# A change to a kernel

A Trainium2 kernel in raw Bass. Each change is traced through the code before it is run; then its result is given, and at the end why.

## The inputs

From the reference program:

~~~python
kernel_name = 'mk_flamingo_gated_d2_seqx_r8_5a30d8'
~~~

The reference program's inputs, by name, type and shape:

~~~text
x: float32 [4, 256, 256]
ctx_2048: float32 [4, 256, 256]
g_xattn: float32 [2]
g_ffn: float32 [2]
L0_xattn_Wq: float32 [256, 256]
L0_xattn_bq: float32 [256]
L0_xattn_Wkv: float32 [256, 512]
L0_xattn_bkv: float32 [512]
L0_xattn_Wp: float32 [256, 256]
L0_xattn_bp: float32 [256]
L0_ffn_router_weight: float32 [32, 256]
L0_ffn_e_bias: float32 [32]
L0_ffn_Wg: float32 [32, 176, 256]
L0_ffn_Wu: float32 [32, 176, 256]
L0_ffn_Wd: float32 [32, 256, 176]
L0_ffn_sWg: float32 [352, 256]
L0_ffn_sWu: float32 [352, 256]
L0_ffn_sWd: float32 [256, 352]
L1_ffn_gate_w: float32 [256, 32]
L1_ffn_wg: float32 [32, 256, 96]
L1_ffn_wu: float32 [32, 256, 96]
L1_ffn_wd: float32 [32, 96, 256]
L1_ffn_sg: float32 [256, 192]
L1_ffn_su: float32 [256, 192]
L1_ffn_sd: float32 [192, 256]
~~~

## The kernel

This version passes the check below. Parts that the changes do not touch are left out, as marked.

~~~python
from contextlib import ExitStack
import concourse.bass as bass
from concourse import mybir
F32 = mybir.dt.float32
F16 = mybir.dt.float16
BF16 = mybir.dt.bfloat16
I32 = mybir.dt.int32
U32 = mybir.dt.uint32
ALU = mybir.AluOpType
ACT = mybir.ActivationFunctionType
AX = mybir.AxisListType
P = 128
T = 1024
NT = T // P
D = 256
KD = D // P
BANK = 512
NH = T // BANK
HEADS0, HD0 = 16, 16
# ... lines 20 to 22 left out
assert PAIRS * HD0 == P and set(zip(Q_PARTS, K_PARTS)) == {(i, j) for i in range(3) for j in range(3)} - {(2, 2)}
# ... lines 24 to 28 left out
TH = NT // 2
# ... lines 30 to 50 left out
        self.engine, self.done, self.count = engine, done, 0
# ... lines 52 to 55 left out
def build(nc, a):
    ctx = ExitStack()
    with ctx:
# ... lines 59 to 62 left out
        psum = ctx.enter_context(nc.psum_tensor("psum", [P, 8, BANK], F32))
        def bank(b, n=1):
            return psum[:, b:b + n, :].rearrange("p b n -> p (b n)")
# ... lines 66 to 73 left out
        oT = sb("oT", [P, KD, T])
        wp = sb("wp", [P, KD, D])
# ... lines 76 to 86 left out
        osb_v = sb("osb_v", [P, 2 * TH * D])
        osb = osb_v[:, 0:TH * D].rearrange("p (t d) -> p t d", t=TH)
        v16 = osb_v[:, TH * D:].bitcast(F16).rearrange("p (t d) -> p t d", t=NT)
        a1pT = (oT[:, :, :].rearrange("p k t -> p (k t)").rearrange("p (j k m) -> p j k m", j=PER_TILE, k=2),
# ... lines 91 to 129 left out
        both = sb("both", [P, IDX, 2, EXPERTS])
# ... lines 131 to 138 left out
        before = sb("before", [P, P])
        ones = sb("ones", [P, P])
# ... lines 141 to 149 left out
        at = {"k": 0, "q": 0}
# ... lines 151 to 158 left out
        k_rows = in_stack("q", NT * HEADS0 * K_SLOTS * HD0, BF16).rearrange("p (x r d) -> p x r d", r=K_SLOTS, d=HD0)
# ... lines 160 to 174 left out
        q_rows = sb("q_rows", [P, NT * HEADS0, PAIRS, HD0], BF16, attention0)
        attention0.close()
        W = sb("W", [P, 44 * 2 * D])
        dn = [v[0:88, i * 2 * D:(i + 1) * 2 * D].rearrange("p (c n) -> p c n", c=2)
              for v in (oT[:, :, :].rearrange("p k t -> p (k t)"), osb_v[:, :]) for i in range(XS_RING // 2)]
# ... lines 180 to 198 left out
        ld = {n: sem("ld_" + n) for n in ("x", "ctxT", "ctok", "wkv", "wq", "wp", "rw", "b", "g")}
# ... lines 200 to 231 left out
        def over_dims(v):
            return v.unsqueeze(2).to_broadcast([P, NT * HEADS0, HD0])
        def q_turned(t, first, n):
            return qstack[:, t // TH, first:first + n, t % TH * P:(t % TH + 1) * P]
        def stack_out(copy, i):
            ps = bank16(4 + i % 4, BF16)
            if i < HEADS0:
                return copy(kstack[:, i, :], ps)
            return copy(q_turned(0, (i - HEADS0) * 8, 8), ps.rearrange("p (h n) -> p h n", h=8))
        def q_tile_turned(pe, ps, t, first, n):
            for i in range(n):
                last = pe.transpose(ps[:, i * P:(i + 1) * P],
                                    q_rows[:, t * HEADS0 + first + i, :, :].rearrange("p r d -> p (r d)"), identb[:, :])
            return last
        with nc.Block() as block:
            @block.sync
            def _(sp):
# ... lines 249 to 260 left out
                sp.dma_start(wp[:, :, :], a["Wp"].rearrange("(k p) n -> p k n", p=P)).then_inc(ld["wp"], 16)
# ... lines 262 to 267 left out
            def _(pool):
# ... lines 269 to 291 left out
                pool.memset(ones[:, :], 1.0)
# ... lines 293 to 303 left out
                pool.affine_select(out=before[:, :], in_=ones[:, :], compare_op=ALU.is_gt, fill=0.0, base=0,
                                   pattern=[[1, P]], channel_multiplier=-1)
            @block.scalar
            def _(act):
# ... lines 308 to 335 left out
                def stacks(first, last):
                    for i in range(first, last):
# ... lines 338 to 348 left out
            def _(dve):
# ... lines 350 to 354 left out
                def evacuate(u, banks, ps, sb_, bias_b):
                    dve.wait_ge(ps, u + 1)
# ... lines 357 to 371 left out
                def repeat(rows, slots, src, part=slice(0, NT * HEADS0)):
                    n, m = part.stop - part.start, len(slots)
                    return dve.tensor_copy(rows[:, part, slots.start:slots.stop, :],
                                           rows[:, part, src:src + 1, :].to_broadcast([P, n, m, HD0]))
# ... lines 376 to 397 left out
                def stacks(first, last):
                    for i in range(first, last):
# ... lines 400 to 402 left out
                quantize(HD0 ** -0.5)
                stacks(0, 10)
                rest(q_rows, 2)
                first, others = slice(0, HEADS0), slice(HEADS0, NT * HEADS0)
                repeat(q_rows, range(1, 3), 0, first)
# ... lines 408 to 412 left out
                repeat(q_rows, range(4, 6), 3, first)
                dve.wait_ge(c1["low"], 2)
                repeat(q_rows, range(7, 8), 6, first).then_inc(c1["rows"], 1)
# ... lines 416 to 422 left out
            def _(pe):
                def project_tokens(act_T, w, ps, banks, turned=None):
                    for u in range(NT // 2):
# ... lines 426 to 432 left out
                        last.then_inc(ps, 1)
# ... lines 434 to 456 left out
                def stack(i):
# ... lines 458 to 460 left out
                    if i < HEADS0:
                        flat = k_rows.rearrange("p (t h) r d -> p t h (r d)", h=HEADS0)
                        for t in range(NT):
                            at_ = slice(t * P, (t + 1) * P)
                            for side in range(2):
                                last = pe.transpose(into[side * P // 2:(side + 1) * P // 2, at_],
                                                    flat[:, t, i, side * HD0:side * HD0 + P // 2], identb[:, :])
# ... lines 468 to 477 left out
                pe.wait_ge(c1["vi"], KD)
                pe.wait_ge(c1["q_sb"], NT // 2)
                for c in range(KD):
                    for t in range(NT):
                        last = pe.transpose(bank16(2 + c, BF16)[:, t * P:(t + 1) * P],
                                            viT[:, c, t * P:(t + 1) * P], identb[:, :])
                    last.then_inc(c1["vt_ps"], 1)
                for i in range(8, HEADS0):
                    stack(i)
                pe.wait_ge(c1["v16"], KD)
                pe.wait_ge(c1["rows"], 2)
                for i in range(HEADS0, STACKS):
                    stack(i)
        UNITS, TILES = (176, 96), (44, 24)
        PART_ROWS, PARTS = (88, 96), (2, 1)
        SHARED = (3, 2)
        SUMMED_ON_PE = (1, 4, 7)
        GATE_SCALE = (2.5, 1.0)
# ... lines 496 to 502 stand in the diff
            for t in range(NT):
                units += [(layer, "shared", t, part) for part in range(SHARED[layer])]
            units += [(layer, "routed", b, 0) for b in range(BLOCKS[layer])]
        FIRST = (0, NT * SHARED[0] + BLOCKS[0])
        LAST = (FIRST[1], len(units))
        def routed(q):
            return units[q][1] == "routed"
        def block_no(q):
            layer, _, b, _ = units[q]
            return layer * BLOCKS[0] + b
        def unit_of_block(n):
            layer = n >= BLOCKS[0]
            return FIRST[layer] + NT * SHARED[layer] + n - layer * BLOCKS[0]
        def ends(q):
            layer, kind, _, part = units[q]
            return kind == "routed" or part == SHARED[layer] - 1
        def item(q):
# ... lines 520 to 546 left out
        c2 = {n: sem("c2_" + n) for n in ("max", "scores", "exp", "p16", "out_ps", "rden", "osb", "q_ps", "q")}
# ... lines 548 to 550 left out
        cp = {n: sem("cp_" + n) for n in (
            "o_ps", "o_sb", "y_ps", "x", "x_ps", "x_sb", "route_ps", "route_sb", "mask", "rank_ps", "ranked", "placed",
            "rep", "rep_ps", "tab")}
        scattered = [sem(f"scattered{i}") for i in range(2)]
        cw = {n: sem("cw_" + n) for n in ("shared", "gu1", "down1")}
        gu0 = [sem(f"cw_gu0_{i}") for i in range(2)]
        xs_in = [sem(f"xs_in{i}") for i in range(XS_RING)]
        dn_in = [sem(f"dn_in{i}") for i in range(XS_RING)]
        y_out = [sem(f"y_out{i}") for i in range(Y_RING)]
        y_in = [sem(f"y_in{i}") for i in range(NT)]
        cf = {n: sem("cf_" + n) for n in (
            "xT_ps", "xT_sb", "g_ps", "s", "h", "hT_ps", "hT_sb", "down", "y_ps", "y_sb", "x_sh", "idx", "half", "pe_sum", "sum")}
        cx = {n: sem("cx_" + n) for n in (
            "scores", "bias", "exp", "rs", "pT_ps", "pT_a", "pT_d", "out_ps", "inv", "out", "x")}
        stored = sem("stored")
        def pT_landed(s):
            return pT_in[s % PT_RING], 16 * (s // PT_RING + 1)
        def y2_landed(layer, t):
            return y_in[t], 16 * (layer + 1)
        def rows_of(layer, t):
# ... lines 571 to 576 stand in the diff
            return slice(t * P, (t + 1) * P)
        with nc.Block() as block:
            @block.sync
            def _(sp):
                def turn(s):
                    sp.wait_ge(c2["p16"], s + 1)
                    if s >= PT_RING:
                        sp.wait_ge(c2["out_ps"], s - PT_RING + 1)
                    sp.dma_start_transpose(pT[:, s % PT_RING, :, :], p16[:, s % P_RING, :]).then_inc(pT_in[s % PT_RING], 16)
                def tiles_in(layer, first, n, done):
                    src = wffn[layer][SHARED[layer] + first:SHARED[layer] + first + n, :, 0:2 * D]
                    at = slice(first * 2 * D, (first + n) * 2 * D)
                    sp.dma_start(W[:, at].rearrange("p (j n) -> p j n", j=n), src.rearrange("j p n -> p j n")).then_inc(done, 16)
                def shared_in(layer):
                    n = SHARED[layer]
                    sp.dma_start(sw[:, 0:n, :], wffn[layer][0:n].rearrange("j p n -> p j n")).then_inc(cw["shared"], 16)
                def table_of(layer, b):
                    n = min(IDX, BLOCKS[layer] - b)
# ... lines 595 to 628 left out
                    sp.dma_start(rows_of(layer, t)[:, 0:k * D], src).then_inc(y_in[t], 16)
                def layer_out(layer):
                    for slot in range(Y_RING):
                        sp.wait_ge(y_out[slot], all_scattered(layer, slot))
                loaded = 0
                for s in range(STEPS):
                    turn(s)
                    if s in SHARED_AT:
                        sp.wait_ge(c2["q_ps"], SHARED_AFTER)
                        part = SHARED_AT.index(s)
                        sp.dma_start(sw[:, part, :], wffn[0][part]).then_inc(cw["shared"], 16)
                    if s in W_AT:
                        sp.wait_ge(c2["scores"], STEPS // 2)
                        tiles_in(0, 16 + W_AT.index(s), 1, gu0[0])
                sp.wait_ge(c2["scores"], STEPS)
                for first in (0, 4, 8, 12, 24, 28, 32, 36, 40):
                    if first == 32:
                        sp.wait_ge(c2["out_ps"], STEPS)
# ... lines 647 to 653 stand in the diff
                    sums_in(0, t)
                shared_in(1)
                for first in range(0, TILES[1], 4):
                    tiles_in(1, first, 4, cw["gu1"])
                sp.wait_ge(cx["pT_ps"], 2 * PAIRS1)
                sp.wait_ge(cf["sum"], NT)
                down1 = wffn[1][SHARED[1]:, :, 2 * D:].rearrange("j (e r) n -> j r e n", r=ROWS)
                for r in range(ROWS):
                    sp.dma_start(dn1[r * TILES[1]:(r + 1) * TILES[1], :, :], down1[:, r, :, :]).then_inc(cw["down1"], 16)
                blocks_in(1)
                layer_out(1)
                o = a["out"].rearrange("(n p) d -> p n d", p=P)
                for t in range(NT):
                    sums_in(1, t)
                for u in range(NT // 2):
                    sp.wait_ge(cf["sum"], NT + 2 * u + 2)
                    sp.dma_start(o[:, UNIT[u], :], x[:, UNIT[u], :]).then_inc(stored, 16)
                sp.wait_ge(stored, 16 * (NT // 2))
            @block.tensor
            def _(pe):
                def scores(s):
                    t, head = step_at(s)
                    if t and head % 8 == 0:
                        pe.wait_ge(c2["q"], 2 * t - 1 + head // 8)
                    if s >= S_RING:
                        pe.wait_ge(c2["exp"], s - S_RING + 1)
                    for n in range(NH):
                        last = pe.matmul(bank(s_bank(s) + n), qstack[:, t // TH, head, t % TH * P:(t % TH + 1) * P],
                                         kstack[:, head, n * BANK:(n + 1) * BANK], start=True, stop=True)
# ... lines 683 to 692 stand in the diff
                        last = pe.matmul(out, unlift[:, :], v, start=False, stop=k == NT - 1)
                    last.then_inc(c2["out_ps"], 1)
                def q_transposed(j):
                    pe.wait_ge(c2["q"], j)
                    if j >= 10:
                        pe.wait_ge(cp["ranked"], j // 2 - 4)
                    q_tile_turned(pe, bank16(1, BF16), 1 + j // 2, j % 2 * 8, 8).then_inc(c2["q_ps"], 1)
                def o_transposed(u):
                    pe.wait_ge(c2["osb"], 2 * u + 2)
                    if u < 3:
                        pe.wait_ge(c2["q"], 10 + 2 * u)
                    if u == NT // 2 - 1:
                        pe.wait_ge(c2["exp"], STEPS)
                    elif u > 0:
                        pe.wait_ge(cp["ranked"], u)
                    ps = bank(post_bank(0, u))
                    for k in range(KD):
                        for i in range(2):
# ... lines 711 to 723 stand in the diff
                    if layer == 1:
                        pe.wait_ge(cp["ranked"], turn_no(1, u) - 1)
                    ps = bank(post_bank(layer, u))
                    for k in range(KD):
                        for i in range(2):
# ... lines 729 to 751 stand in the diff
                        pe.wait_ge(cx["pT_a"], PAIRS1)
                    nb = BLOCKS[layer]
                    for i in range(4):
                        last = pe.matmul(bank(7)[:, i * P:i * P + nb], rep[:, i, :], ident[:, 0:nb], start=True, stop=True)
                    last.then_inc(cp["rep_ps"], 1)
                def x_block_transposed(q):
                    layer, _, b, _ = units[q]
                    n = block_no(q)
                    slot = b % XS_RING
                    pe.wait_ge(xs_in[slot], 16 * ring_turn(layer, b, XS_RING))
                    if b == 0:
                        pe.wait_ge(cp["tab"], layer + 1)
                    if n >= 2:
                        pe.wait_ge(cf["xT_sb"], n - 1)
                    ps = bank((7, 0)[n % 2])
                    for k in range(KD):
                        last = pe.transpose(ps[:, k * P:(k + 1) * P], xs[:, slot, k * P:(k + 1) * P], ident[:, :])
                    last.then_inc(cf["xT_ps"], 1)
# ... lines 770 to 775 left out
                def gate_up(q):
# ... lines 777 to 781 left out
                    if kind == "shared":
                        pe.wait_ge(cw["shared"], 16 * (SHARED[0] + layer))
                        pe.wait_ge(cp["x_sb"], turn_no(layer, index // 2))
                        for k in range(KD):
                            last = pe.matmul(out, xT[:, k, tile_cols(index)], sw[:, part, k * D:(k + 1) * D],
# ... lines 787 to 801 left out
                def h_transposed(q):
# ... lines 803 to 805 left out
                    _, rows, parts = unit_shape(q)
                    for c in range(parts):
                        last = pe.transpose(bank(4)[0:rows, c * P:(c + 1) * P], h[:, q % 2, c * rows:(c + 1) * rows], ident[:, :])
                    last.then_inc(cf["hT_ps"], 1)
                def down(q):
# ... lines 811 to 815 left out
                    _, rows, parts = unit_shape(q)
# ... lines 817 to 819 left out
                    for c in range(parts):
# ... lines 821 to 826 left out
                        last = pe.matmul(out, hT[0:rows, q % 2, c * P:(c + 1) * P], w, start=part == 0 and c == 0,
                                         stop=ends(q) and c == parts - 1)
                    last.then_inc(cf["down"], 1)
                def ffn(layer, i):
                    first, end = FIRST[layer], LAST[layer]
                    q = first + i
# ... lines 833 to 838 left out
                    if first <= q - 1 < end:
                        h_transposed(q - 1)
                    if first <= q - 2 < end:
# ... lines 842 to 878 left out
                                             ctxT[:, k, t * P + j * HD1:t * P + (j + 1) * HD1],
                                             a1pT[t % 2][:, j, k, :], start=k == 0, stop=k == 1, skip_group_check=True)
                    pe.wait_ge(cx["rs"], 2 * t + 2)
                    for m in range(2):
                        for j in range(PER_TILE):
                            at = j % 2 * 2 + m
                            inverse = a1rs[:, (2 * t + j // 2) % A1_RING, at:at + 1]
                            last = pe.matmul(bank(0)[j * HD1:(j + 1) * HD1, D + m * P:D + (m + 1) * P],
                                             inverse.to_broadcast([P, HD1]), ident[:, :], start=True, stop=True,
                                             skip_group_check=True)
                    last.then_inc(cx["out_ps"], 1)
                of_block = {}
                for s in range(S_RING):
                    scores(s)
                for s in range(STEPS + LAG):
                    if s + S_RING < STEPS:
                        scores(s + S_RING)
                    w, at = divmod(s, 2 * HEADS0)
# ... lines 897 to 910 stand in the diff
                        attend(s - LAG)
                    if s == STEPS:
                        pe.wait_ge(c2["exp"], STEPS)
                    if s in (STEPS, STEPS + 1):
                        ffn(0, s - STEPS)
                for i in range(2, LAST[0] - FIRST[0] + 2):
# ... lines 917 to 923 stand in the diff
                        route(0, 3)
                    elif i == 9:
                        rank(0, 3)
                    elif i == 12:
                        spread(0)
                    ffn(0, i)
                for i in range(2 * NT + 7):
                    u, at = divmod(i - 8, 4)
                    if i < 2 * NT:
                        scores1(i)
                    if 2 <= i < 2 * NT + 2:
                        turn1(i - 2, 0)
                        turn1(i - 2, 1)
                    if 4 <= i < 2 * NT + 4 and i % 2 == 0:
                        attend1((i - 4) // 2)
                    if at == 0 and 0 <= u < NT // 2:
                        x_transposed(1, u)
                    elif at == 1 and 0 <= u < NT // 2:
                        route(1, u)
# ... lines 943 to 947 left out
                    if at == 2 and 0 <= u < NT // 2:
                        rank(1, u)
# ... lines 950 to 960 left out
            def _(act):
                def exp(s):
                    t, head = step_at(s)
                    act.wait_ge(c2["max"], s + 1)
                    if s >= 2:
                        act.wait_ge(c2["p16"], s - 1)
                    act.activation(e[:, s % 2, :], bank(s_bank(s), 2), ACT.Exp, bias=nmax[:, s % S_RING:s % S_RING + 1],
                                   accum_out=esum[:, t, head:head + 1]).then_inc(c2["exp"], 1)
                def o_out(u):
                    act.wait_ge(cp["o_ps"], u + 1)
                    for k in range(KD):
                        last = act.activation(oT[:, k, pair_cols(u)], bank(post_bank(0, u))[:, k * D:(k + 1) * D],
# ... lines 973 to 978 left out
                def route_out(layer, u):
                    act.wait_ge(cp["route_ps"], turn_no(layer, u))
# ... lines 981 to 1005 left out
                def ffn(layer, i):
                    first, end = FIRST[layer], LAST[layer]
                    q = first + i
# ... lines 1009 to 1014 left out
                    if first <= q - 2 < end and routed(q - 2):
# ... lines 1016 to 1021 left out
                    for u in range(2):
                        for m in range(2):
                            at = 2 * u + m
                            last = act.activation(a1p[:, n % A1_RING, u, m, :], bank(2 + 2 * (n % 2) + u)[:, m * D:(m + 1) * D],
                                                  ACT.Exp, bias=a1nb[:, n % A1_RING, at:at + 1],
                                                  accum_out=a1sum[:, n % A1_RING, at:at + 1])
                    last.then_inc(cx["exp"], 1)
                def inverse_out1(t):
                    act.wait_ge(cx["out_ps"], t + 1)
                    act.activation(inv1[:, :], bank(0)[:, D:2 * D], ACT.Copy, scale=tgate[:, 1:2]).then_inc(cx["inv"], 1)
                def turned1(n):
                    t = n // 2
                    act.wait_ge(cx["pT_ps"], 2 * n + 2)
                    if t >= 2:
                        act.wait_ge(cx["out_ps"], t - 1)
                    act.activation(a1pT[t % 2][:, n % 2 * 2 + 1, :, :], bank(7).rearrange("p (k m) -> p k m", k=2),
                                   ACT.Copy).then_inc(cx["pT_a"], 1)
                for s in range(STEPS):
# ... lines 1040 to 1052 stand in the diff
                        o_out(3)
                    elif i == 6:
                        norm_apply(act, 6, 3, cn[0]["rstd"], cn[0]["xn"])
                    elif i == 7:
                        x_out(0, 3)
                    elif i == 8:
                        route_out(0, 3)
                    ffn(0, i)
                norm_apply(act, 0, 0, cn[1]["rstd"], cn[1]["xn"], 1)
                norm_apply(act, 1, 1, cn[1]["rstd"], cn[1]["xn"], 1)
                for i in range(2 * NT + 6):
                    u, at = divmod(i - 8, 4)
                    if at == 0 and 0 <= u < NT // 2:
                        norm_apply(act, 2 * u, u, cn[2]["rstd"], cn[2]["xn"])
                    elif at == 1 and 0 <= u < NT // 2:
                        x_out(1, u)
                    if i == 2 * NT + 5:
                        ffn(1, 3)
# ... lines 1071 to 1081 left out
                    if 2 <= i < 2 * NT + 2:
                        turned1(i - 2)
                for i in range(4, LAST[1] - FIRST[1] + 2):
                    ffn(1, i)
            @block.vector
            def _(dve):
                step = Chain(dve, chain["dve"])
                def row_max(s):
                    dve.wait_ge(c2["scores"], s + 1)
                    if s >= S_RING:
                        dve.wait_ge(c2["exp"], s - S_RING + 1)
                    dve.tensor_reduce(nmax[:, s % S_RING:s % S_RING + 1], bank(s_bank(s), 2), AX.X,
                                      ALU.max, negate=True).then_inc(c2["max"], 1)
                def inverse_sum(t):
                    dve.wait_ge(c2["exp"], (t + 1) * HEADS0)
                    dve.reciprocal(rden[:, t, :], esum[:, t, :]).then_inc(c2["rden"], 1)
                def heads(v):
                    return v.rearrange("p (h d) -> p h d", h=HEADS0)
# ... lines 1100 to 1110 stand in the diff
                    norm_stats(dve, step, 2 * u, cn[0]["stats"])
                def over_tokens(v, n):
                    return v.unsqueeze(1).to_broadcast([P, n, EXPERTS])
                def pick_first(values, found, n):
                    for t in range(n):
                        last = dve.max(found[:, t, :], values[:, t, :])
                    step(last)
                def pick_marked(values, found, marked, n):
                    for t in range(n):
                        last = dve.match_replace(marked[:, t, :], found[:, t, :], values[:, t, :], -BIG)
                    step(last)
                def choose0(part, u):
                    sc, sf, ch = score[:, :, :], sfc[:, :, :], chosen[:, :, :]
                    if part == 0:
                        dve.wait_ge(cp["route_sb"], turn_no(0, u))
                        step(dve.tensor_scalar(sc, sc, 0.5, 0.5, ALU.mult, ALU.add))
                        if u == 0:
                            dve.memset(gpad[:, :, GROUPS:], BIG)
                        step(dve.tensor_tensor(sf, sc, over_tokens(eb_b[:, :], 2), ALU.add))
                    elif part == 1:
                        four = sf.rearrange("p t (g i) -> p (t g) i", g=GROUPS)
                        two_of = pairs[:, :, :, :].rearrange("p t g i -> p (t g) i")
                        dve.tensor_tensor(two_of[:, :, 0:3], four[:, :, 0:3], four[:, :, 1:4], ALU.add)
                        dve.tensor_tensor(two_of[:, :, 3:5], four[:, :, 0:2], four[:, :, 2:4], ALU.add)
                        step(dve.tensor_tensor(two_of[:, :, 5:6], four[:, :, 0:1], four[:, :, 3:4], ALU.add))
                    elif part == 2:
                        step(dve.tensor_reduce(gpad[:, :, 0:GROUPS], pairs[:, :, :, :], AX.X, ALU.max))
                        pick_first(gpad, top8, 2)
                    elif part == 3:
                        pick_marked(gpad, top8, gout, 2)
                        step(dve.tensor_tensor(gmask[:, :, :], gout[:, :, 0:GROUPS], gpad[:, :, 0:GROUPS], ALU.not_equal))
                    elif part == 4:
                        step(dve.tensor_tensor(ch.rearrange("p t (g i) -> p (t g) i", g=GROUPS),
                                               sf.rearrange("p t (g i) -> p (t g) i", g=GROUPS),
                                               gmask[:, :, :].rearrange("p t g -> p (t g)").unsqueeze(2)
                                               .to_broadcast([P, 2 * GROUPS, 4]), ALU.mult))
                        pick_first(chosen, top8, 2)
                    elif part == 5:
                        pick_marked(chosen, top8, sfc, 2)
                        dve.tensor_tensor(mask[:, UNIT[u], :], sf, ch, ALU.not_equal).then_inc(cp["mask"], 1)
# ... lines 1151 to 1159 left out
                def place(part, layer, u):
                    k = TOP[layer]
                    here = UNIT[u]
                    flat = "p t e -> p (t e)"
                    if part == 0:
                        dve.wait_ge(cp["mask"], turn_no(layer, u))
                        dve.tensor_tensor_scan(kx[:, :, :].rearrange(flat), restart[:, :, :].rearrange(flat),
                                               mask[:, here, :].rearrange(flat), 0.0, ALU.mult, ALU.add)
                        sc = masked[:, :, 0:EXPERTS] if layer else score[:, :, :]
                        step(dve.tensor_tensor(wgt[:, :, :], mask[:, here, :], sc, ALU.mult))
                        dve.tensor_tensor(xaug[:, here, D:D + EXPERTS], kx[:, :, :],
                                          token_row[:, layer, here].unsqueeze(2).to_broadcast([P, 2, EXPERTS]), ALU.add)
                        step(dve.tensor_reduce(den[:, :], wgt[:, :, :], AX.X, ALU.add))
                    elif part == 1:
                        step(dve.tensor_scalar(den[:, :], den[:, :], 1e-20, None, ALU.add))
                        step(dve.reciprocal(den[:, :], den[:, :]))
                        step(dve.tensor_scalar(den[:, :], den[:, :], tgate[:, 2 + layer:3 + layer], GATE_SCALE[layer],
                                               ALU.mult, ALU.mult))
                        dve.tensor_tensor(xaug[:, here, D + EXPERTS:], wgt[:, :, :],
                                          den[:, :].unsqueeze(2).to_broadcast([P, 2, EXPERTS]), ALU.mult)
                    elif part == 2:
                        dve.wait_ge(cp["rank_ps"], turn_no(layer, u))
                        ps = bank(post_bank(layer, u))
                        step(dve.scalar_tensor_tensor(pos[:, :, :], ps[:, 0:2 * EXPERTS].rearrange("p (t e) -> p t e", t=2), 1.0,
                                                      over_tokens(base[:, u % 2, :], 2), ALU.add, ALU.add))
                        dve.tensor_tensor(base[:, 1 - u % 2, :], base[:, u % 2, :], ps[:, 2 * EXPERTS:3 * EXPERTS],
                                          ALU.add).then_inc(cp["ranked"], 1)
                        step(dve.tensor_tensor(pos[:, :, :], pos[:, :, :], mask[:, here, :], ALU.mult))
                    else:
                        pick_first(pos, posf, 2)
                        dve.tensor_scalar(posi[:, here, 0:k], posf[:, :, 0:k], 1.0, None, ALU.subtract).then_inc(cp["placed"], 1)
                def tables(part, layer):
                    nb = BLOCKS[layer]
                    if part == 0:
# ... lines 1194 to 1198 left out
                        step(dve.tensor_tensor_scan(endb[:, :], ones[:, 0:EXPERTS], nblk[:, :], 0.0, ALU.mult, ALU.add))
# ... lines 1200 to 1204 left out
                        step(dve.scalar_tensor_tensor(junk[:, 1, :], endb[:, :], row_no[:, :], ones[:, 0:EXPERTS], ALU.is_le,
# ... lines 1206 to 1217 left out
                    else:
                        dve.wait_ge(cp["rep_ps"], layer + 1)
                        ps = bank(7)
                        dve.tensor_copy(tab[0:1, 0, 0:nb], ps[0:1, 3 * P:3 * P + nb])
                        dve.tensor_scalar(tab[0:1, 1, 0:nb], ps[0:1, 0:nb], EXPERTS - 1.0, None, ALU.min)
                        dve.tensor_copy(block_expert[:, 0:nb], ps[:, 0:nb])
# ... lines 1224 to 1226 left out
                        step(dve.tensor_scalar(low[:, 0:nb], ps[:, P:P + nb], row_no[:, :], None, ALU.is_le))
                        dve.scalar_tensor_tensor(filled[:, 0:nb], ps[:, 2 * P:2 * P + nb], row_no[:, :], low[:, 0:nb],
# ... lines 1229 to 1244 left out
                def hidden_turned(q):
                    _, rows, parts = unit_shape(q)
# ... lines 1247 to 1249 left out
                    dve.tensor_copy(hT[0:rows, q % 2, 0:parts * P], bank(4)[0:rows, 0:parts * P]).then_inc(cf["hT_sb"], 1)
# ... lines 1251 to 1277 left out
                def ffn(layer, i):
                    first, end = FIRST[layer], LAST[layer]
                    q = first + i
                    if first <= q - 1 < end:
# ... lines 1282 to 1284 left out
                    if first <= q - 2 < end and not routed(q - 2) and ends(q - 2):
# ... lines 1286 to 1333 left out
                        dve.wait_ge(cx["out_ps"], t - 1)
                    dve.tensor_copy(a1pT[t % 2][:, n % 2 * 2, :, :], bank(6).rearrange("p (k m) -> p k m", k=2)).then_inc(cx["pT_d"], 1)
                def tile_out1(t):
                    dve.wait_ge(cx["inv"], t + 1)
                    dve.tensor_tensor(out1[:, :], bank(0)[:, 0:D], inv1[:, :], ALU.mult).then_inc(cx["out"], 1)
                    dve.wait_ge(cx["out"], t + 1)
                    dve.tensor_tensor(x[:, t, :], x[:, t, :], out1[:, :], ALU.add).then_inc(cx["x"], 1)
                    if t % 2 == 1:
                        dve.wait_ge(cx["x"], t + 1)
                        norm_stats(dve, step, t - 1, cn[2]["stats"])
                def q_out(j):
                    dve.wait_ge(c2["q_ps"], j + 1)
                    dve.tensor_copy(q_turned(1 + j // 2, j % 2 * 8, 8),
                                    bank16(1, BF16).rearrange("p (h n) -> p h n", h=8)).then_inc(c2["q"], 1)
                for s in range(STEPS):
                    row_max(s)
                    if s - 3 in TURN_AT:
                        q_out(TURN_AT.index(s - 3))
# ... lines 1352 to 1369 stand in the diff
                        tile_out(NT - 1)
                    elif i == 4:
                        post_x(3)
                    elif i == 8:
                        for part in range(6):
                            choose0(part, 3)
                        place(0, 0, 3)
                        place(1, 0, 3)
                    elif i == 9:
                        place(2, 0, 3)
                        place(3, 0, 3)
                    elif i == 10:
                        tables(0, 0)
                    elif i == 13:
                        tables(1, 0)
                    ffn(0, i)
                for t in range(2):
                    routed_sum(0, t)
                    sums_normed(t, 1)
                for i in range(2 * NT + 8):
# ... lines 1390 to 1392 left out
                    elif at == 1 and 0 <= u < 2:
                        place(2, 1, u)
                        place(3, 1, u)
# ... lines 1396 to 1403 left out
                    if at == 1 and 2 <= u < NT // 2:
                        place(2, 1, u)
                        place(3, 1, u)
# ... lines 1407 to 1415 left out
                    if at == 0 and 0 <= u < NT // 2:
                        place(0, 1, u)
                        place(1, 1, u)
# ... lines 1419 to 1427 left out
            def _(pool):
                step = Chain(pool, chain["pool"])
                def quantize(s):
                    pool.wait_ge(c2["exp"], s + 1)
                    if s >= P_RING:
                        pool.wait_ge(*pT_landed(s - P_RING))
                    pool.tensor_scalar(p16[:, s % P_RING, :], e[:, s % 2, :], PMAX, LIFT, ALU.mult,
                                       ALU.add).then_inc(c2["p16"], 1)
# ... lines 1436 to 1445 left out
                        xs_dram[layer][:, :], bass.IndirectOffsetOnAxis(posi[:, t, k:k + 1], 0), xaug[:, t, :],
                        None).then_inc(scattered[layer], 16)
                def y_scatter(layer, b):
                    n = layer * BLOCKS[0] + b
                    pool.wait_ge(cf["y_sb"], n + 1)
                    pool.wait_ge(cf["idx"], n + 1)
                    slot = b % XS_RING
                    pool.indirect_dma_start(
                        y_dram[layer][:, :], bass.IndirectOffsetOnAxis(idxi[:, slot:slot + 1], 0), ybuf[:, b % Y_RING, :],
                        None).then_inc(y_out[b % Y_RING], 16)
                def half_sum(layer, t):
                    n = TOP[layer] // 2 * D
                    y = rows_of(layer, t)
                    pool.wait_ge(*y2_landed(layer, t))
                    step(pool.tensor_tensor(y[:, 0:n], y[:, 0:n], y[:, n:2 * n], ALU.add))
                    n //= 2
                    pool.tensor_tensor(y[:, 0:n], y[:, 0:n], y[:, n:2 * n], ALU.add).then_inc(cf["half"], 1)
                sent = 0
# ... lines 1464 to 1472 stand in the diff
                    if j == 41:
                        norm_rstd(pool, step, 6, 3, cn[0]["stats"], cn[0]["rstd"])
                    elif sent < j < 44:
                        pool.wait_ge(cf["s"], j - sent - (j > 41))
                    elif j == 44:
                        pool.wait_ge(cp["route_sb"], turn_no(0, 3))
                    elif 46 <= j < 50:
                        pool.wait_ge(cf["s"], j - 37)
                    elif j == 50:
                        pool.wait_ge(cp["rep"], 1)
                    elif 51 <= j < 62:
                        pool.wait_ge(cf["s"], j - 38)
                    scatter(0, j)
                for b in range(BLOCKS[0]):
                    y_scatter(0, b)
                def rstd1(t, n, turn):
                    norm_rstd(pool, step, t, turn, cn[1]["stats"], cn[1]["rstd"], 1.0 / SCALE1 ** 2, n)
                def rstd2(u):
                    norm_rstd(pool, step, 2 * u, u, cn[2]["stats"], cn[2]["rstd"])
                rstd1(0, 1, 0)
                rstd1(1, 1, 1)
                for t in range(2, 5):
                    half_sum(0, t)
                rstd1(2, 2, 2)
                for t in range(5, NT):
# ... lines 1498 to 1585 left out
~~~

## The check

Each version is built for the chip and then run in the instruction-level simulator with its race detector on. The run must end, and the outputs must be finite and agree with the reference within bounds. A version can fail by a data race, a semaphore race, a deadlock, NaN or inf, wrong values, a read of memory that it has not written, or a refusal by the build. The simulator fills memory that was never written with NaN and refuses most reads of bytes that still belong to an earlier tile.

## Change 1, to the kernel above

~~~diff
--- before.py
+++ after.py
@@ -496,7 +496,7 @@
         STEPS = HEADS0 * NT
         SHARED_AT, SHARED_AFTER = (48, 52, 56), 4
         W_AT = range(70, 102, 4)
-        TURN_AT = [*range(2, 32, 3), 61, 64, 93, 96]
+        TURN_AT = [*range(2, 32, 3), 63, 66, 95, 98]
         wffn = (a["wffn0"], a["wffn1"])
         units = []
         for layer in range(2):
@@ -571,6 +571,8 @@
             return y2_last[t] if layer else y2[t % Y2_RING]
         def all_scattered(layer, slot):
             return 16 * (len(range(slot, BLOCKS[0], Y_RING)) + layer * len(range(slot, BLOCKS[1], Y_RING)))
+        def o_half(t):
+            return bank(0)[:, t % 2 * D:(t % 2 + 1) * D]
         def pair_cols(u):
             return slice(2 * u * P, (2 * u + 2) * P)
         def tile_cols(t):
@@ -647,7 +649,7 @@
                     sp.wait_ge(gu0[loaded % 2], 16 * ((loaded % 2 == 0) * len(W_AT) + loaded // 2))
                     tiles_in(0, first, 4, gu0[loaded % 2])
                     loaded += 1
-                sp.wait_ge(cp["y_ps"], NT // 2)
+                sp.wait_ge(cp["y_ps"], NT)
                 blocks_in(0)
                 layer_out(0)
                 for t in range(NT):
@@ -683,10 +685,10 @@
                     last.then_inc(c2["scores"], 1)
                 def attend(s):
                     t, head = step_at(s)
-                    if head == 0 and t >= 1:
-                        pe.wait_ge(c2["osb"], t)
+                    if head == 0 and t >= 2:
+                        pe.wait_ge(c2["osb"], t - 1)
                     pe.wait_ge(*pT_landed(s))
-                    out = bank(0)[:, head * HD0:(head + 1) * HD0]
+                    out = o_half(t)[:, head * HD0:(head + 1) * HD0]
                     for k in range(NT):
                         v = v16[:, k, head * HD0:(head + 1) * HD0]
                         pe.matmul(out, pT[:, s % PT_RING, k, :], v, start=k == 0, stop=False)
@@ -711,13 +713,12 @@
                             last = pe.transpose(ps[:, k * D + i * P:k * D + (i + 1) * P],
                                                 osb[:, (2 * u + i) % TH, k * P:(k + 1) * P], ident[:, :])
                     last.then_inc(cp["o_ps"], 1)
-                def project(u):
+                def project(u, i):
                     pe.wait_ge(cp["o_sb"], u + 1)
                     ps = bank(post_bank(0, u))
-                    for i in range(2):
-                        for k in range(KD):
-                            last = pe.matmul(ps[:, i * D:(i + 1) * D], oT[:, k, tile_cols(2 * u + i)], wp[:, k, :],
-                                             start=k == 0, stop=k == KD - 1)
+                    for k in range(KD):
+                        last = pe.matmul(ps[:, i * D:(i + 1) * D], oT[:, k, tile_cols(2 * u + i)], wp[:, k, :],
+                                         start=k == 0, stop=k == KD - 1)
                     last.then_inc(cp["y_ps"], 1)
                 def x_transposed(layer, u):
                     pe.wait_ge(cn[2 * layer]["xn"], 2 * u + 2)
@@ -729,23 +730,26 @@
                             last = pe.transpose(ps[:, k * D + i * P:k * D + (i + 1) * P], xn[:, 2 * u + i, k * P:(k + 1) * P],
                                                 ident[:, :])
                     last.then_inc(cp["x_ps"], 1)
-                def route(layer, u):
+                def route(layer, u, tiles=(0, 1)):
                     pe.wait_ge(cp["x_sb"], turn_no(layer, u))
                     ps = bank(post_bank(layer, u))
-                    for i in range(2):
+                    for i in tiles:
                         for k in range(KD):
                             last = pe.matmul(ps[:, i * EXPERTS:(i + 1) * EXPERTS], xT[:, k, tile_cols(2 * u + i)],
                                              rw[:, layer, k, :], start=k == 0, stop=k == KD - 1)
-                    last.then_inc(cp["route_ps"], 1)
-                def rank(layer, u):
+                    if 1 in tiles:
+                        last.then_inc(cp["route_ps"], 1)
+                def rank(layer, u, parts=(0, 1)):
                     pe.wait_ge(cp["mask"], turn_no(layer, u))
                     first, second = mask[:, 2 * u, :], mask[:, 2 * u + 1, :]
                     one, two, total = [bank(post_bank(layer, u))[:, i * EXPERTS:(i + 1) * EXPERTS] for i in range(3)]
-                    pe.matmul(one, before[:, :], first, start=True, stop=True)
-                    pe.matmul(two, before[:, :], second, start=True, stop=False)
-                    pe.matmul(two, ones[:, :], first, start=False, stop=True)
-                    pe.matmul(total, ones[:, :], first, start=True, stop=False)
-                    pe.matmul(total, ones[:, :], second, start=False, stop=True).then_inc(cp["rank_ps"], 1)
+                    if 0 in parts:
+                        pe.matmul(one, before[:, :], first, start=True, stop=True)
+                        pe.matmul(two, before[:, :], second, start=True, stop=False)
+                        pe.matmul(two, ones[:, :], first, start=False, stop=True)
+                    if 1 in parts:
+                        pe.matmul(total, ones[:, :], first, start=True, stop=False)
+                        pe.matmul(total, ones[:, :], second, start=False, stop=True).then_inc(cp["rank_ps"], 1)
                 def spread(layer):
                     pe.wait_ge(cp["rep"], layer + 1)
                     if layer == 1:
@@ -897,14 +901,14 @@
                     if 1 <= w <= 3:
                         if at == 5:
                             o_transposed(w - 1)
-                        elif at == 7:
-                            project(w - 1)
-                        elif at == 11:
+                        elif 7 <= at < 9:
+                            project(w - 1, at - 7)
+                        elif at == 14:
                             x_transposed(0, w - 1)
-                        elif at == 13:
-                            route(0, w - 1)
-                        elif at == 23:
-                            rank(0, w - 1)
+                        elif 16 <= at < 18:
+                            route(0, w - 1, (at - 16,))
+                        elif 25 <= at < 27:
+                            rank(0, w - 1, (at - 25,))
                     if s in TURN_AT:
                         q_transposed(TURN_AT.index(s))
                     if s >= LAG:
@@ -917,7 +921,8 @@
                     if i == 3:
                         o_transposed(3)
                     elif i == 4:
-                        project(3)
+                        project(3, 0)
+                        project(3, 1)
                     elif i == 7:
                         x_transposed(0, 3)
                     elif i == 8:
@@ -1040,13 +1045,13 @@
                     exp(s)
                     w, at = divmod(s, 2 * HEADS0)
                     if 1 <= w <= 3:
-                        if at == 7:
+                        if at == 6:
                             o_out(w - 1)
-                        elif at == 11:
+                        elif at == 13:
                             norm_apply(act, 2 * w - 2, w - 1, cn[0]["rstd"], cn[0]["xn"])
-                        elif at == 13:
+                        elif at == 15:
                             x_out(0, w - 1)
-                        elif at == 15:
+                        elif at == 18:
                             route_out(0, w - 1)
                 for i in range(LAST[0] - FIRST[0] + 2):
                     if i == 3:
@@ -1100,11 +1105,11 @@
                 def tile_out(t):
                     dve.wait_ge(c2["out_ps"], (t + 1) * HEADS0)
                     dve.wait_ge(c2["rden"], t + 1)
-                    dve.tensor_tensor(heads(osb[:, t % TH, :]), heads(bank(0)[:, 0:D]),
+                    dve.tensor_tensor(heads(osb[:, t % TH, :]), heads(o_half(t)),
                                       rden[:, t, :].unsqueeze(2).to_broadcast([P, HEADS0, HD0]), ALU.mult).then_inc(c2["osb"], 1)
                 def post_x(u):
                     two = slice(2 * u, 2 * u + 2)
-                    dve.wait_ge(cp["y_ps"], u + 1)
+                    dve.wait_ge(cp["y_ps"], 2 * u + 2)
                     dve.scalar_tensor_tensor(x[:, two, :], bank(post_bank(0, u)).rearrange("p (t n) -> p t n", t=2), tgate[:, 0:1],
                                              x[:, two, :], ALU.mult, ALU.add).then_inc(cp["x"], 1)
                     dve.wait_ge(cp["x"], u + 1)
@@ -1352,18 +1357,18 @@
                     t, at = divmod(s, HEADS0)
                     if t and at == 2:
                         inverse_sum(t - 1)
-                    elif t and at == 6:
+                    elif t and at == 5:
                         tile_out(t - 1)
                     w, at = divmod(s, 2 * HEADS0)
                     if 1 <= w <= 3:
-                        if at == 11:
+                        if at == 10:
                             post_x(w - 1)
-                        elif 17 <= at < 23:
-                            choose0(at - 17, w - 1)
-                        elif 23 <= at < 25:
-                            place(at - 23, 0, w - 1)
-                        elif 27 <= at < 29:
-                            place(at - 25, 0, w - 1)
+                        elif 20 <= at < 26:
+                            choose0(at - 20, w - 1)
+                        elif 26 <= at < 28:
+                            place(at - 26, 0, w - 1)
+                        elif 29 <= at < 31:
+                            place(at - 27, 0, w - 1)
                 inverse_sum(NT - 1)
                 for i in range(LAST[0] - FIRST[0] + 2):
                     if i == 2:
@@ -1464,9 +1469,9 @@
                 for s in range(STEPS):
                     quantize(s)
                     w, at = divmod(s, 2 * HEADS0)
-                    if 1 <= w <= 3 and at == 9:
+                    if 1 <= w <= 3 and at == 11:
                         norm_rstd(pool, step, 2 * w - 2, w - 1, cn[0]["stats"], cn[0]["rstd"])
-                    if s >= 61 and s % 2 == 1:
+                    if s >= 63 and s % 2 == 1:
                         scatter(0, sent)
                         sent += 1
                 for j in range(sent, NT * TOP[0]):
~~~

### Trace

1. Hunks in order.
 - `TURN_AT` tail: 61, 64, 93, 96 become 63, 66, 95, 98 (PSUM bank 1, `c2["q_ps"]`, `c2["q"]`).
 - `o_half(t)`: a 256-column half of bank 0, chosen by t % 2.
 - Sync: `y_ps` wait becomes NT = 8.
 - `attend`: `osb` wait loosened to t - 1, output in `o_half(t)`.
 - `project`: one tile per call, one `y_ps` increment per call.
 - `route`, `rank`: may be issued in two parts, with the increment in the last.
 - PE step table: project 7-8, x_transposed 14, route 16-17, rank 25-26.
 - PE tail: `project(3, 0)`, `project(3, 1)`.
 - ACT steps: 6, 13, 15, 18.
 - DVE: `tile_out` reads `o_half(t)`, `post_x` waits for 2u + 2; tile_out at 5, post_x at 10, choose0 20-25, place 26-27 and 29-30.
 - Pool: norm_rstd at 11, scatters from s = 63.

2. `y_ps` count. There are four units with two increments each, 8 in all. `post_x(u)` waits for 2u + 2: 2, 4, 6, 8. Sync waits for `NT` = 8, after project(3, 1). Both agree. Other waits on `y_ps` in unprinted lines cannot be checked.

3. `route` and `rank` parts. `route(0, u, (0,))` has no increment; `(1,)` carries it, and matmuls complete in program order. Layer 1 keeps the defaults. For `rank`, part 0 holds three matmuls and part 1 two, with `.then_inc(cp["rank_ps"], 1)` on the last. The group for `two` opens and closes inside part 0, so the start of `total` clears bits of finished groups only.

4. How large is LAG? Its definition is left out. `o_transposed(w - 1)` stands at PE step 32w + 5, ahead of that step's `attend`, and needs osb = 2w, hence `attend(32w - 1)` at step 32w - 1 + LAG. The passing code had this placement, so LAG is at most 5. `tile_out(t - 1)` at DVE step 16t + 5 needs `attend(16t - 1)` at PE step at most 16t + 4, whose scores need only row_max(16t + 4). No cycle arises there.

5. First window, w = 1.
 - DVE 37 tile_out(1), PE 37 o_transposed(0), ACT 38 o_out(0).
 - PE 39 and 40 project, DVE 42 post_x, Pool 43 norm_rstd.
 - ACT 45 norm_apply, PE 46 x_transposed, ACT 47 x_out.
 - PE 48 and 49 route, ACT 50 route_out, DVE 52 to 57 choose0.
 - PE 57 and 58 rank, DVE 61 place(2), DVE 62 place(3).

 PE step s requires exp(s), and each exp needed precedes the dependent post step. PE 57 waits for the mask from DVE 57; that step needs scores(57), issued at PE step 54. The window is free of cycles, and w = 2, 3 shift it by 32.

6. Turned q tiles. j = 10 at PE 63 needs ranked 1, from DVE 61. q_out(10) is at DVE 66 and q_transposed(11) at PE 66. q_out(11) at DVE 69 supplies q = 12 for o_transposed(1) at PE 69. That DVE step depends on scores(69), issued at PE 66. For w = 3 the same runs at 95, 98 and 101 with ranked 2 from DVE 93. Tile 7 is needed by scores(112), issued at PE 109. These hold.

7. Can PE and DVE meet in bank 0? Bytes: tile t and tile t + 1 use different halves, and tile t + 2 waits for osb = t + 1, so the bytes are safe. By bank: `attend(16)` no longer waits for tile_out(0). With LAG at most 5, its step's scores need at most exp(21), hence row_max(21), which DVE issues before tile_out(0). Nothing printed orders the PE write after that DVE read. The Trainium skill's PSUM page says two engines on one bank and quadrant at once collide even at disjoint columns. For even t, o_transposed can close it if LAG = 5; odd t stay open. In time, though, with LAG = 5 the read follows row_max(21) directly while PE waits for the later exp(21), so actual overlap is possible rather than certain. This stays a live hazard.

8. Pool's `sent`. Before, s = 61, 63, ..., 127 gave 34 scatters; now 63, ..., 127 gives 33. Data is ready: the first scatter at 63 follows place(3) at DVE 62, number 16 comes at s = 95 after DVE 94, and number 32 at s = 127 after DVE 126.

9. What else uses `sent`? The tail loop has `elif sent < j < 44: pool.wait_ge(cf["s"], j - sent - (j > 41))`. Old values: j = 35 waits for 1, j = 40 for 6, j = 42 for 7, j = 43 for 8. New values: j = 34 waits for 1, j = 40 for 7, j = 42 for 8, j = 43 for 9. The constants 41, 44 and j - 37 are unchanged.

10. Is s = 7 available at j = 40? ACT runs `elif i == 6: norm_apply(act, 6, 3, cn[0]["rstd"], cn[0]["xn"])` before `ffn(0, 6)`. The body incrementing `cf["s"]` is left out, but its pace shows: units enter at q = first + i, one per i, and the old waits fit one increment per unit exactly (6 before the rstd at j = 41, 7 after, 8 before route_out at i = 8, then j = 46 waiting for 9). After i = 5, s is therefore 6.

11. Follow the cycle. Pool at j = 40 waits for s >= 7, which ACT gives in ffn(0, 6). ACT is first held in norm_apply(6) for the rstd of turn 3. Pool computes that at `if j == 41: norm_rstd(pool, step, 6, 3, ...)`, after j = 40 on the same in-order queue. The body of norm_apply is not printed, but it consumes `cn[0]["rstd"]` across engines and must wait for it. DVE's stats from post_x(3) do not help. Neither Pool nor ACT can proceed.

12. j = 43 waiting for 9 would be harmless, since route_out(0, 3) on ACT at i = 8 does not need Pool's later scatters. The one fatal place is j = 40.

13. Weighing. The cycle at j = 40 occurs on every schedule, given one `s` increment per unit. The bank 0 sharing from step 7 comes earlier in the run but depends on actual overlap or on a detector working by bank. Forecast: the run stops with Pool and ACT waiting on each other; a bank conflict report is the main alternative.

Verdict before the run: it deadlocks (chance of passing: 10 in 100).

### Result

The version failed with a data race.

~~~text
PsumBankConflict: PSUM bank conflict (core 0): PE WRITE(psum) and the earlier DVE READ(psum) both use PSUM bank 0, partitions 0-31, and nothing orders them: the earlier instruction is DVE instruction #90 and engine PE is only synchronized with DVE instructions through #88.
Prior Instruction I-19661 : DVE TensorTensor wait:S[c2_rden]>=1 out=[dt.float32@osb_v_set:[[2048, 128], [1, 256]]] in=[dt.float32@psum_set:[[4096, 128], [1, 256]], dt.float32@rden_set:[[128, 128], [1, 16], [0, 16]]] op=AluOpType.mult  update:S[c2_osb]++1
Current Instruction I-6526 :  PE Matmult wait:S[c2_pT_in0]>=80 out=[dt.float32@psum_set+256:[[4096, 128], [1, 16]]] in=[dt.float16@osb_v_set+2048:[[4096, 128], [1, 16]], dt.float16@pT_set:[[4096, 128], [1, 128]]] start_tensor_calc=True stop_tensor_calc=False tile_size=(128, 128) tile_position=(0, 0) 
~~~

## Trying a fix

Step 7 found it: PE's write at `psum_set+256`, `attend` for tile 1, is synchronized through DVE #88, not #90, `tile_out(0)`. Disjoint halves share bank 0, so `attend` needs osb >= t. Steps 9 to 11 also show `sent` 33 shifting Pool's waits; those are restored.

~~~diff
--- before.py
+++ after.py
@@ -686,6 +686,6 @@
                 def attend(s):
                     t, head = step_at(s)
-                    if head == 0 and t >= 2:
-                        pe.wait_ge(c2["osb"], t - 1)
+                    if head == 0 and t >= 1:
+                        pe.wait_ge(c2["osb"], t)
                     pe.wait_ge(*pT_landed(s))
                     out = o_half(t)[:, head * HD0:(head + 1) * HD0]
@@ -1478,6 +1478,6 @@
                     if j == 41:
                         norm_rstd(pool, step, 6, 3, cn[0]["stats"], cn[0]["rstd"])
-                    elif sent < j < 44:
-                        pool.wait_ge(cf["s"], j - sent - (j > 41))
+                    elif sent + 1 < j < 44:
+                        pool.wait_ge(cf["s"], j - sent - 1 - (j > 41))
                     elif j == 44:
                         pool.wait_ge(cp["route_sb"], turn_no(0, 3))
~~~

Every first write of a tile now follows the previous `tile_out`, one step earlier than in the passing kernel, so the wait adds no cycle there. Pool waits for 1 at j = 35, 6 at j = 40 and 8 at j = 43, as before. The new step table and the split `project` remain, and a left-out wait on `cp["y_ps"]` that still counts one increment per unit is the main risk. Passing is likelier than not. Chance of passing: 80 in 100.

The patched version passed the check.

The run confirms that the two edits together pass; neither was run alone, and the patched version was not run on a chip. The restored `osb` wait cures the conflict without extra order, since each tile's first write needs the previous read finished. It takes back the overlap of `tile_out(t - 1)` with tile t's writes, so `o_half` still alternates the halves but no longer serves a purpose. The step table and the split calls remain. The Pool edit restores the old counts, but no run reached that deadlock.

## Why change 1 failed

Order is owed by bank and quadrant, whatever the columns: the message applies that rule, and the Trainium skill's PSUM page gives it. Before the change, `pe.wait_ge(c2["osb"], t)` for `t >= 1` protected these lines.

A chip would be exposed too: that page measured a TensorE write against a VectorE read at disjoint columns as `PSUM_COLLISION` when they overlap in time. This kernel on a chip: not run.

The trace in hindsight. Step 7 found the exact pair, and its remark that overlap in time is "possible rather than certain" holds. The error is in step 13 and the verdict, which ranked the pair second because it "depends on actual overlap or on a detector working by bank". The race detector asks for an order, not for an overlap in time, and at t = 1 the order is missing on every schedule: step 7 itself had shown that PE need only be past row_max(21), which DVE issues before `tile_out(0)`. The pair also occurs at tile 1, long before Pool reaches j = 40 after all of `STEPS`.

The deadlock of steps 9 to 11 is likely real but was not run: the failing run stopped earlier, and the patched version carries both edits. It rests on lines that are left out, the increment of `cf["s"]` and the body of `norm_apply`, so step 13 was too sure of it.

To carry over. When an accumulator is double-buffered by halves of one PSUM bank and the writer's wait for the reader is loosened, check the order between the two engines by bank and quadrant, not by bytes alone. Where no chain of waits gives that order, it is missing on every schedule, whether or not the accesses overlap in a given run.
